# A change to a kernel

A Trainium2 kernel in raw Bass. Each change is traced through the code before it is run; then its result is given, and at the end why.

## The inputs

From the reference program:

~~~python
kernel_name = 'mk_gnn_preln_d1_gnn_r64_26ff06'
~~~

The reference program's inputs, by name, type and shape:

~~~text
x: float32 [100000, 64]
src: int32 [25000]
dst: int32 [25000]
edge_attr_4: float32 [25000, 4]
L0_gnn_deg_hist: float32 [11]
L0_gnn_weight: float32 [1, 64, 64]
L0_gnn_W_e: float32 [3, 64]
L0_gnn_b_e: float32 [64]
L0_gnn_W_pre: float32 [192, 64]
L0_gnn_b_pre: float32 [64]
L0_gnn_W_post: float32 [832, 64]
L0_gnn_b_post: float32 [64]
L0_gnn_W_ih: float32 [192, 64]
L0_gnn_W_hh: float32 [192, 64]
L0_gnn_b_ih: float32 [192]
L0_gnn_b_hh: float32 [192]
~~~

## The kernel

This version passes the check below. Parts that the changes do not touch are left out, as marked.

~~~python
import concourse.bass as bass
from concourse import mybir
from contextlib import ExitStack
NODES, C, EDGES = 100000, 64, 25000
P = 128
BLOCKS = 25
GROUPS = 32
ROWS = P * GROUPS
STRIDE = (NODES - ROWS) // (BLOCKS - 1)
CHUNKS = 4
GC = GROUPS // CHUNKS
TILES = 8
EB = P * TILES
HALF = EB // 2
TH = TILES // 2
ALL_TILES = BLOCKS * TILES
EDGES_PADDED = BLOCKS * EB
RC = EDGES_PADDED // P
OUT_OF_RANGE = 1 << 20
BIG = 1.5e38
EPS = 1e-5
PARTS = 3
AR = 5
KEEP_ROW = PARTS * PARTS * AR
PER_STEP = 31
assert STRIDE * (BLOCKS - 1) + ROWS == NODES and EDGES <= EDGES_PADDED
class At:
    def __init__(self, j, off):
        self.j, self.off = j, off
    def times(self, per, plus=0):
        c = per * self.off + plus
        return c if self.j is None else self.j * (2 * per) + c
    def pair(self, per):
        c = per * (self.off // 2 + 1)
        return c if self.j is None else self.j * per + c
    def next(self, n=1):
        return At(self.j, self.off + n)
    @property
    def par(self):
        return self.off % 2
def wait(e, sem, value):
    if isinstance(value, int) and value <= 0:
        return
    e.wait_ge(sem, value)
def gnn_kernel(nc, x, gidx, key_l, next_l, key_r, prev_r, key_b, attr_r, ew_l, ident, w_t, w_pre, w_post,
               wih_t, whh_t, we_t, b_pre, b_post, bih_c, bhh_c, bih_r, bhh_r, deg_hist, out):
    f32, bf16, i32 = mybir.dt.float32, mybir.dt.bfloat16, mybir.dt.int32
    ALU, ACT, AX = mybir.AluOpType, mybir.ActivationFunctionType, mybir.AxisListType.X
    ctx = ExitStack()
    with ctx:
        def sb(name, shape, dt=f32):
            return ctx.enter_context(nc.sbuf_tensor(name, shape, dt))
        def pb(name, shape):
            return ctx.enter_context(nc.psum_tensor(name, shape, f32))
        def sem(name):
            return ctx.enter_context(nc.semaphore(name))
        cnt_rows = nc.dram_tensor("cnt_rows", (P, RC), f32, kind="Internal").ap()
        keep_rows = nc.dram_tensor("keep_rows", (P, RC), bf16, kind="Internal").ap()
        attr_rows = nc.dram_tensor("attr_rows", (PARTS * AR, P, RC), bf16, kind="Internal").ap()
        wau_rows = nc.dram_tensor("wau_rows", (AR, PARTS, C), bf16, kind="Internal").ap()
        bias_rows = nc.dram_tensor("bias_rows", (1, PARTS, 4 * C), bf16, kind="Internal").ap()
        GIDX = sb("GIDX", [P, ALL_TILES * 2], i32)
        SIDX = sb("SIDX", [P, ALL_TILES], i32)
        COEFS = sb("COEFS", [P, ALL_TILES, 4])
        ID = sb("ID", [P, P])
        DW = sb("DW", [P, 4, P])
        DB = sb("DB", [P, 4])
        QW = sb("QW", [P, P])
        WAUG = sb("WAUG", [P, P], bf16)
        SELK = sb("SELK", [P, P], bf16)
        OW1 = sb("OW1", [P, 3 * C])
        OW2 = sb("OW2", [P, 3 * C])
        SW = sb("SW", [P, 4 * C])
        SBIAS = sb("SBIAS", [P, 2, 4 * C], bf16)
        ONESB = sb("ONESB", [P, P], bf16)
        ATT = [sb(f"ATT{i}", [P, EB], bf16) for i in range(2)]
        X = [sb(f"X{i}", [P, GROUPS, C]) for i in range(2)]
        XN = [sb(f"XN{i}", [P, GROUPS, C]) for i in range(2)]
        SQ = sb("SQ", [P, GROUPS, C])
        HT = [sb(f"HT{i}", [P, 512]) for i in range(2)]
        SR = [sb(f"SR{i}", [P, 512]) for i in range(2)]
        SZ = [sb(f"SZ{i}", [P, 512]) for i in range(2)]
        T = sb("T", [P, 512])
        U = [sb(f"U{i}", [P, 512]) for i in range(2)]
        NN = [sb(f"NN{i}", [P, 512]) for i in range(2)]
        D = sb("D", [P, 512])
        Y = [sb(f"Y{i}", [P, 512]) for i in range(2)]
        SUM = sb("SUM", [P, GROUPS + 2 * TILES])
        MEAN = sb("MEAN", [P, GROUPS + 2 * TILES])
        SSQ = sb("SSQ", [P, GROUPS + 2 * TILES])
        VAR = sb("VAR", [P, GROUPS + 2 * TILES])
        RSTD = sb("RSTD", [P, GROUPS + 2 * TILES])
        IX = [sb(f"IX{i}", [P, 2 * TILES], i32) for i in range(2)]
        XG = [sb(f"XG{i}", [P, TILES, 2, C]) for i in range(2)]
        EC = sb("EC", [P, TILES, 2, C])
        ESQ = sb("ESQ", [P, TILES * 2, C])
        HS = sb("HS", [P, TILES, C])
        V = sb("V", [P, TILES, 2 * C])
        HO = [sb(f"HO{i}", [P, TILES, 2 * C]) for i in range(2)]
        XD = [sb(f"XD{i}", [P, TILES, C]) for i in range(2)]
        COEF = [sb(f"COEF{i}", [P, TILES, 4]) for i in range(2)]
        VTS = sb("VTS", [P, EB])
        H = sb("H", [P, HALF])
        CAP = sb("CAP", [P, HALF])
        S = sb("S", [P, EB])
        MX = [sb(f"MX{i}", [P, EB]) for i in range(2)]
        MS = sb("MS", [P, TILES, 2 * C])
        M2 = sb("M2", [P, TILES, C])
        MST = sb("MST", [P, EB])
        T1 = sb("T1", [P, TH, 2 * C])
        OS = sb("OS", [P, TH, C])
        HOT = sb("HOT", [P, EB])
        RZ = sb("RZ", [P, TILES, 2 * C])
        TG = sb("TG", [P, TH, C])
        UG = sb("UG", [P, TILES, C])
        NG = sb("NG", [P, TILES, C])
        DG = sb("DG", [P, TILES, C])
        RES = [sb(f"RES{i}", [P, TILES, C]) for i in range(2)]
        SIX = [sb(f"SIX{i}", [P, TILES], i32) for i in range(2)]
        TIN = pb("TIN", [P, 512])
        TOUT = pb("TOUT", [P, 512])
        GATE = pb("GATE", [P, 4, 512])
        EP = pb("EP", [P, EB])
        EPT = EP[:, :].rearrange("p (t c) -> p t c", c=2 * C)
        EPW = EP[:, :].rearrange("p (t c) -> p t c", c=4 * C)
        KL = sb("KL", [P, ALL_TILES], i32)
        NL = sb("NL", [P, ALL_TILES], i32)
        KR = sb("KR", [P, RC], i32)
        PR = sb("PR", [P, RC], i32)
        spare = XN[1][:, :, :].rearrange("p g c -> p (g c)")
        AR_IN = spare[:, 0:4 * RC].rearrange("p (k c) -> p k c", k=4)
        EW = sb("EW", [P, ALL_TILES])
        W0 = sb("W0", [P, ALL_TILES])
        W1 = sb("W1", [P, ALL_TILES])
        W2 = sb("W2", [P, ALL_TILES])
        IDX = sb("IDX", [P, RC])
        KEEP = sb("KEEP", [P, RC], bf16)
        LOC = sb("LOC", [P, RC])
        CARRY = sb("CARRY", [1, P + 1])
        LAST = sb("LAST", [P, 1])
        CNT_R = sb("CNT_R", [P, RC])
        CNT_T = sb("CNT_T", [RC // 2, 2, P])
        AE = spare[:, 4 * RC:(4 + AR) * RC].rearrange("p (k c) -> p k c", k=AR)
        APART = X[1][:, :, :].rearrange("p g c -> p (g c)").bitcast(bf16)[:, 0:PARTS * AR * RC]\
            .rearrange("p (i k c) -> p i k c", i=PARTS, k=AR)
        ONE = sb("ONE", [P, 1])
        ZERO1 = sb("ZERO1", [P, 1])
        WT2 = sb("WT2", [C, 2, C])
        WPRE = sb("WPRE", [C, 3, C])
        WP0 = sb("WP0", [C, C])
        STDW = sb("STDW", [C, 3, C])
        WIHD = sb("WIHD", [C, 3, 2, C])
        WIH2 = sb("WIH2", [P, 3 * C])
        WHH2 = sb("WHH2", [P, 3 * C])
        WET = sb("WET", [C, 4])
        WAU = sb("WAU", [AR, C])
        WAUR = sb("WAUR", [AR, C])
        WAUP = sb("WAUP", [AR, PARTS, C], bf16)
        BPC = sb("BPC", [C, 1])
        BV = sb("BV", [C, 1])
        BIC = sb("BIC", [P, 3])
        BHC = sb("BHC", [P, 3])
        BIR = sb("BIR", [1, 3 * C])
        BHR = sb("BHR", [1, 3 * C])
        BROW = sb("BROW", [1, 4 * C])
        BRES = sb("BRES", [1, 4 * C])
        BPART = sb("BPART", [1, PARTS, 4 * C], bf16)
        DH = sb("DH", [P, 11])
        LDH = sb("LDH", [P, 11])
        AVG = sb("AVG", [P, 1])
        IAVG = sb("IAVG", [P, 1])
        LG = sb("LG", [P, ALL_TILES])
        ILG = sb("ILG", [P, ALL_TILES])
        NOEDGE = sb("NOEDGE", [P, 8])
        M1D = sb("M1D", [C, 2, C])
        names = """setup_loaded ident_loaded zeroed flags_made iota_made logs_ready split_saved split_loaded
            prep prep_ready cnt_saved cnt_loaded chain chain_act tables_ready
            x_loaded0 x_loaded1 stored0 stored1 blocks_final att_loaded0 att_loaded1
            td_done td_copied gates_done sig_r sig_z t_u tanh_d y_ready to_done out_done
            xc_ready ec_ready squares var_ready sd_ready norm_done xg_used
            vt_done vt_copied qk_done qk_evac scan_done st_done ms_read v_ready std_ready
            t2_done t2_copied o_done od_done t3_done t3_copied g_done sig_g gru_u tanh_g res_done
            gathered0 gathered1 scattered0 scattered1 index_copied index_seen""".split()
        q = {n: sem(n) for n in names}
        x_loaded, stored, att_loaded, gathered, scattered = (
            [q[n + "0"], q[n + "1"]] for n in ("x_loaded", "stored", "att_loaded", "gathered", "scattered"))
        def rows(t, start):
            return t[bass.ds(start, ROWS), :].rearrange("(p g) c -> p g c", p=P)
        loads = [
            (KR[:, :], key_r), (PR[:, :], prev_r), (AR_IN[:, :, :], attr_r), (KL[:, :], key_l), (NL[:, :], next_l),
            (GIDX[:, :], gidx), (EW[:, :], ew_l), (DH[:, :], deg_hist.partition_broadcast(P)),
            (WT2[:, 0, :], w_t), (WT2[:, 1, :], w_t),
            (WPRE[:, :, :], w_pre.rearrange("(a k) c -> k a c", k=C)), (WP0[:, :], w_post[0:C, :]),
            (WIH2[0:C, :], wih_t), (WIH2[C:P, :], wih_t), (WHH2[0:C, :], whh_t), (WHH2[C:P, :], whh_t),
            (WIHD[:, :, 0, :], wih_t.rearrange("k (g c) -> k g c", c=C)),
            (WIHD[:, :, 1, :], wih_t.rearrange("k (g c) -> k g c", c=C)),
            (WET[:, :], we_t), (WAU[AR - 1:AR, :], b_pre), (BPC[:, :], b_post),
            (BIC[0:C, :], bih_c), (BIC[C:P, :], bih_c), (BHC[0:C, :], bhh_c), (BHC[C:P, :], bhh_c),
            (BIR[:, :], bih_r), (BHR[:, :], bhh_r),
        ]
        for k in range(3):
            base = C + 4 * C * k
            cols = slice(C * k, C * k + C)
            loads += [(OW1[0:C, cols], w_post[base:base + C, :]), (OW1[C:P, cols], w_post[base + 3 * C:base + 4 * C, :]),
                      (OW2[0:C, cols], w_post[base + 2 * C:base + 3 * C, :]), (OW2[C:P, cols], w_post[base + C:base + 2 * C, :]),
                      (STDW[:, k, :], w_post[base + 3 * C:base + 4 * C, :])]
        SETUP_LOADS = 16 * len(loads)
        block = ctx.enter_context(nc.Block())
        @block.sync
        def _(sp):
            sp.dma_start(ID[:, :], ident).then_inc(q["ident_loaded"], 16)
            for to, of in loads:
                sp.dma_start(to, of).then_inc(q["setup_loaded"], 16)
            sp.dma_start(X[0][:, :, :], rows(x, 0)).then_inc(x_loaded[0], 16)
            sp.wait_ge(q["flags_made"], 1)
            sp.dma_start(keep_rows, KEEP[:, :]).then_inc(q["split_saved"], 16)
            sp.wait_ge(q["flags_made"], 2)
            sp.dma_start(attr_rows.rearrange("k p c -> p k c"), APART[:, :, :, :].rearrange("p i k c -> p (i k) c"))\
                .then_inc(q["split_saved"], 16)
            sp.wait_ge(q["flags_made"], 3)
            sp.dma_start(cnt_rows, CNT_R[:, :]).then_inc(q["cnt_saved"], 16)
            sp.wait_ge(q["cnt_saved"], 16)
            counts = cnt_rows.rearrange("p c -> (p c)").rearrange("(a t p) -> t a p", a=2, p=P)
            sp.dma_start(CNT_T[:, :, :], counts).then_inc(q["cnt_loaded"], 16)
            sp.wait_ge(q["flags_made"], 4)
            sp.dma_start(wau_rows, WAUP[:, :, :]).then_inc(q["split_saved"], 16)
            sp.wait_ge(q["flags_made"], 5)
            sp.dma_start(bias_rows, BPART[:, :, :]).then_inc(q["split_saved"], 16)
            sp.wait_ge(q["split_saved"], 64)
            sp.wait_ge(q["zeroed"], 1)
            n = 0
            for j in range(PARTS):
                for i in range(PARTS):
                    at = (j * PARTS + i) * AR
                    sp.dma_start(WAUG[at:at + AR, 0:C], wau_rows[:, j, :]).then_inc(q["split_loaded"], 16)
                    n += 1
            for a in range(2):
                sp.dma_start(SBIAS[0:PARTS, a, :], bias_rows[0, :, :]).then_inc(q["split_loaded"], 16)
                n += 1
            assert n == 11
            keep_flat = keep_rows.rearrange("p c -> (p c)").rearrange("(a n) -> a n", a=1)
            attr_flat = attr_rows.rearrange("k p c -> k (p c)")
            def load_attributes(b):
                start = b.times(EB)
                start = start if isinstance(start, int) else sp.snap(start)
                wait(sp, q["qk_done"], b.next(-1).times(2))
                for j in range(PARTS):
                    sp.dma_start(ATT[b.par][j * PARTS * AR:(j + 1) * PARTS * AR, :], attr_flat[:, bass.ds(start, EB)])\
                        .then_inc(att_loaded[b.par], 16)
                sp.dma_start(ATT[b.par][KEEP_ROW:KEEP_ROW + 1, :], keep_flat[:, bass.ds(start, EB)])\
                    .then_inc(att_loaded[b.par], 16)
            load_attributes(At(None, 0))
            def step(i, more=True):
                here = i.times(STRIDE)
                here = here if isinstance(here, int) else sp.snap(here)
                if i.j is not None or i.off > 0:
                    sp.wait_ge(stored[1 - i.par], i.next(-1).pair(16))
                    sp.sem_inc(q["blocks_final"], 1)
                if more:
                    then = i.next().times(STRIDE)
                    then = then if isinstance(then, int) else sp.snap(then)
                    sp.dma_start(X[1 - i.par][:, :, :], rows(x, then)).then_inc(x_loaded[1 - i.par], 16)
                    load_attributes(i.next())
# ... lines 264 to 266 left out
            step(At(None, 1))
            with sp.Fori(0, (BLOCKS - 3) // 2) as j:
                step(At(j, 2))
                step(At(j, 3))
            step(At(None, BLOCKS - 1), more=False)
            sp.wait_ge(stored[0], At(None, BLOCKS - 1).pair(16))
            sp.sem_inc(q["blocks_final"], 1)
        @block.gpsimd
        def _(pool):
            pool.memset(ATT[0][:, :], 0.0)
            pool.memset(ATT[1][:, :], 0.0)
            pool.memset(WAUG[:, :], 0.0)
            pool.memset(SBIAS[:, :, :], 0.0)
            pool.memset(ONESB[:, :], 1.0)
            pool.memset(SELK[:, :], 0.0)
            pool.memset(DW[:, :, :], 0.0)
            pool.memset(SW[:, :], 0.0)
            pool.memset(CARRY[:, :], 0.0)
            pool.memset(ONE[:, :], 1.0)
            pool.memset(ZERO1[:, :], 0.0).then_inc(q["zeroed"], 1)
            pool.wait_ge(q["zeroed"], 1)
            pool.affine_select(out=SELK[:, :], in_=SELK[:, :], compare_op=ALU.not_equal, fill=1.0, base=-KEEP_ROW,
                               pattern=[[0, P]], channel_multiplier=1)
            pool.iota(IDX[:, :], pattern=[[1, RC]], base=0, channel_multiplier=RC,
                      allow_small_or_imprecise_dtypes=True).then_inc(q["iota_made"], 1)
            pool.wait_ge(q["setup_loaded"], SETUP_LOADS)
            pool.wait_ge(q["tables_ready"], 1)
            bound = pool.to_reg(NODES - 1)
            def gather(b):
                at = b.times(2 * TILES)
                at = at if isinstance(at, int) else pool.snap(at)
                wait(pool, q["xg_used"], b.next(-1).times(1))
                pool.tensor_copy(IX[b.par][:, :], GIDX[:, bass.ds(at, 2 * TILES)]).then_inc(q["index_copied"], 1)
                wait(pool, q["index_copied"], copies(b, 0))
                pool.sem_inc(q["index_seen"], 1)
                for t in range(TILES):
                    for w in range(2):
                        pool.indirect_dma_start(
                            XG[b.par][:, t, w, :], None, x,
                            bass.IndirectOffsetOnAxis(IX[b.par][:, 2 * t + w:2 * t + w + 1], 0),
                            bounds_check=bound, oob_is_err=False).then_inc(gathered[b.par], 16)
            def copies(b, scatter):
                if scatter:
                    return b.times(2, 4)
                if b.j is None and b.off < 3:
                    return b.off + 1
                return b.times(2, -2)
            def scatter(b, last=False):
                at = b.times(TILES)
                at = at if isinstance(at, int) else pool.snap(at)
                wait(pool, scattered[b.par], b.next(-2).pair(16 * TILES))
                pool.wait_ge(q["res_done"], b.times(1, 1))
                pool.wait_ge(q["blocks_final"], BLOCKS if last else b.times(1, 2))
                pool.tensor_copy(SIX[b.par][:, :], SIDX[:, bass.ds(at, TILES)]).then_inc(q["index_copied"], 1)
                wait(pool, q["index_copied"], b.times(2, 5) if not last else b.off + BLOCKS + 1)
                pool.sem_inc(q["index_seen"], 1)
                for t in range(TILES):
                    pool.indirect_dma_start(
                        out, bass.IndirectOffsetOnAxis(SIX[b.par][:, t:t + 1], 0), RES[b.par][:, t, :], None,
                        bounds_check=bound, oob_is_err=False).then_inc(scattered[b.par], 16)
            gather(At(None, 0))
            gather(At(None, 1))
            gather(At(None, 2))
            for k in range(2):
                gather(At(None, 3 + k))
                scatter(At(None, k))
            with pool.Fori(0, (BLOCKS - 5) // 2) as j:
                for k in range(2):
                    gather(At(j, 5 + k))
                    scatter(At(j, 2 + k))
            scatter(At(None, BLOCKS - 3), last=True)
            scatter(At(None, BLOCKS - 2), last=True)
            scatter(At(None, BLOCKS - 1), last=True)
            for par in range(2):
                pool.wait_ge(scattered[par], 16 * TILES * ((BLOCKS + 1 - par) // 2))
        @block.vector
        def _(dve):
            done = [0]
            base = [At(None, 0), 0]
            def chained(ins):
                ins.then_inc(q["chain"], 1)
                done[0] += 1
            def settle():
                dve.wait_ge(q["chain"], base[0].times(PER_STEP, base[1] + done[0]))
            def link(ins):
                chained(ins)
                settle()
            tt, ts, stt, copy = dve.tensor_tensor, dve.tensor_scalar, dve.scalar_tensor_tensor, dve.tensor_copy
            dve.wait_ge(q["setup_loaded"], SETUP_LOADS)
            dve.wait_ge(q["iota_made"], 1)
            copy(W2[:, :], KR[:, :])
# ... lines 358 to 365 left out
            for i in range(PARTS):
                link(copy(APART[:, i, :, :], AE[:, :, :]))
                if i < PARTS - 1:
                    link(tt(AE[:, :, :], AE[:, :, :], APART[:, i, :, :], ALU.subtract))
            dve.sem_inc(q["flags_made"], 1)
            link(tt(W2[:, :], W2[:, :], IDX[:, :], ALU.mult))
            link(tt(W2[:, :], IDX[:, :], W2[:, :], ALU.subtract))
            link(dve.tensor_tensor_scan(LOC[:, :], W2[:, :], W2[:, :], 0.0, ALU.max, ALU.max))
            copy(LAST[:, :], LOC[:, RC - 1:RC]).then_inc(q["prep_ready"], 1)
            dve.wait_ge(q["prep"], 1)
            link(copy(LG[0:1, 0:P], GATE[0:1, 0, 0:P]))
            link(dve.tensor_tensor_scan(CARRY[:, 1:P + 1], LG[0:1, 0:P], LG[0:1, 0:P], 0.0, ALU.max, ALU.max))
            dve.sem_inc(q["prep_ready"], 1)
            dve.wait_ge(q["prep"], 2)
            link(copy(LAST[:, :], TIN[:, 0:1]))
            link(stt(W2[:, :], LOC[:, :], LAST[:, 0:1], IDX[:, :], ALU.max, ALU.subtract))
            ts(CNT_R[:, :], W2[:, :], -1.0, 1.0, ALU.mult, ALU.add).then_inc(q["flags_made"], 1)
            copy(W0[:, :], KL[:, :])
            link(copy(W1[:, :], NL[:, :]))
            link(tt(W1[:, :], W0[:, :], W1[:, :], ALU.is_equal))
            link(stt(W1[:, :], W1[:, :], float(OUT_OF_RANGE), W0[:, :], ALU.mult, ALU.add))
            link(copy(SIDX[:, :], W1[:, :]))
            dve.wait_ge(q["prep"], 3)
            copy(QW[0:C, 0:C], GATE[0:C, 1, 0:C])
            ts(QW[0:C, C:P], GATE[0:C, 1, 0:C], -1.0, None, ALU.mult)
            copy(QW[C:P, 0:C], GATE[C:P, 1, C:P])
            ts(QW[C:P, C:P], GATE[C:P, 1, C:P], -1.0, None, ALU.mult)
            copy(M1D[:, 0, :], GATE[0:C, 2, 0:C])
            copy(M1D[:, 1, :], GATE[0:C, 2, 0:C])
            copy(WAU[0:4, :], GATE[0:4, 3, 0:C])
            ts(OW2[C:P, :], OW2[C:P, :], -1.0, None, ALU.mult)
            tt(BIC[:, 0:2], BIC[:, 0:2], BHC[:, 0:2], ALU.add)
            tt(BROW[:, 0:2 * C], BIR[:, 0:2 * C], BHR[:, 0:2 * C], ALU.add)
            copy(BROW[:, 2 * C:3 * C], BHR[:, 2 * C:3 * C])
            link(copy(BROW[:, 3 * C:4 * C], BIR[:, 2 * C:3 * C]))
            tt(BROW[:, 0:2 * C], BROW[:, 0:2 * C], EP[0:1, 0:2 * C], ALU.add)
            tt(BROW[:, 3 * C:4 * C], BROW[:, 3 * C:4 * C], EP[0:1, 2 * C:3 * C], ALU.add)
            dve.wait_ge(q["logs_ready"], 1)
            link(dve.tensor_reduce(AVG[:, :], LDH[:, :], AX, ALU.add))
            link(ts(AVG[:, :], AVG[:, :], 1.0 / 11, None, ALU.mult))
            dve.reciprocal(IAVG[:, :], AVG[:, :])
# ... lines 407 to 411 left out
            link(dve.memset(NOEDGE[:, 0:1], EPS ** 0.5))
            dve.sem_inc(q["prep_ready"], 1)
            for i in range(PARTS):
                link(copy(WAUP[:, i, :], WAU[:, :] if i == 0 else WAUR[:, :]))
                if i < PARTS - 1:
                    link(tt(WAUR[:, :], WAU[:, :] if i == 0 else WAUR[:, :], WAUP[:, i, :], ALU.subtract))
            dve.sem_inc(q["flags_made"], 1)
            for i in range(PARTS):
                link(copy(BPART[:, i, :], BROW[:, :] if i == 0 else BRES[:, :]))
                if i < PARTS - 1:
                    link(tt(BRES[:, :], BROW[:, :] if i == 0 else BRES[:, :], BPART[:, i, :], ALU.subtract))
            dve.sem_inc(q["flags_made"], 1)
            dve.wait_ge(q["prep"], 4)
            link(tt(BV[:, :], TOUT[0:C, 0:1], BPC[:, :], ALU.add))
            dve.sem_inc(q["prep_ready"], 1)
            for g in range(2):
                for h in range(2):
# ... lines 429 to 448 left out
            link(copy(W0[:, RC // 2:RC], GATE[:, 0, P:P + RC // 2]))
            dve.sem_inc(q["prep_ready"], 1)
            copy(COEFS[:, :, 3], EW[:, :])
            dve.reciprocal(COEFS[:, :, 0], W0[:, :])
            dve.wait_ge(q["logs_ready"], 2)
# ... lines 454 to 456 left out
            link(tt(COEFS[:, :, 2], ILG[:, :], COEFS[:, :, 1], ALU.mult))
            dve.sem_inc(q["tables_ready"], 1)
            def spread(ap, n):
                return ap.unsqueeze(len(ap.shape)).to_broadcast(list(ap.shape) + [n])
            E0 = GROUPS
            E1 = GROUPS + 2 * TILES
            def centre(b):
                dve.wait_ge(x_loaded[b.par], b.pair(16))
                link(dve.tensor_reduce(SUM[:, 0:E0], X[b.par][:, :, :], AX, ALU.add))
                link(ts(MEAN[:, 0:E0], SUM[:, 0:E0], 1.0 / C, None, ALU.mult))
                wait(dve, q["td_done"], b.next(-1).times(CHUNKS))
# ... lines 468 to 470 left out
                xg = XG[b.par][:, :, :, :].rearrange("p t w c -> p (t w) c")
                link(dve.tensor_reduce(SUM[:, E0:E1], xg, AX, ALU.add))
                link(ts(MEAN[:, E0:E1], SUM[:, E0:E1], 1.0 / C, None, ALU.mult))
                tt(EC[:, :, :, :].rearrange("p t w c -> p (t w) c"), xg, spread(MEAN[:, E0:E1], C), ALU.subtract)\
                    .then_inc(q["ec_ready"], 1)
            def variance(b):
                dve.wait_ge(q["squares"], b.times(2, 1))
                dve.tensor_reduce(SSQ[:, 0:E0], SQ[:, :, :], AX, ALU.add)
                dve.wait_ge(q["squares"], b.times(2, 2))
                link(dve.tensor_reduce(SSQ[:, E0:E1], ESQ[:, :, :], AX, ALU.add))
                wait(dve, q["norm_done"], b.times(1))
                ts(VAR[:, :], SSQ[:, :], 1.0 / C, EPS, ALU.mult, ALU.add).then_inc(q["var_ready"], 1)
            def normalise(b):
                dve.wait_ge(q["sd_ready"], b.times(1, 1))
                link(dve.reciprocal(RSTD[:, :], VAR[:, :]))
                link(tt(XN[b.par][:, :, :], XN[b.par][:, :, :], spread(RSTD[:, 0:E0], C), ALU.mult))
                at = b.times(TILES)
                at = at if isinstance(at, int) else dve.snap(at)
                ts(COEF[b.par][:, :, :], COEFS[:, bass.ds(at, TILES), :], 1.0, None, ALU.mult)
                rs = RSTD[:, E0:E1].rearrange("p (t w) -> p t w", w=2)
                stt(HO[b.par][:, :, 0:C], EC[:, :, 0, :], 0.0, spread(rs[:, :, 0], C), ALU.max, ALU.mult)
                link(stt(HS[:, :, :], EC[:, :, 1, :], 0.0, spread(rs[:, :, 1], C), ALU.max, ALU.mult))
                copy(XD[b.par][:, :, :], XG[b.par][:, :, 0, :]).then_inc(q["xg_used"], 1)
                wait(dve, q["vt_done"], b.times(1))
# ... lines 495 to 497 left out
            def gate_n(i, c):
                dve.wait_ge(q["sig_r"], i.times(CHUNKS, c + 1))
                dve.wait_ge(q["gates_done"], i.times(4 * CHUNKS, 4 * c + 3))
                link(stt(T[:, :], GATE[:, 2, :], DB[:, 2:3], SR[c % 2][:, :], ALU.add, ALU.mult))
                dve.wait_ge(q["gates_done"], i.times(4 * CHUNKS, 4 * c + 4))
                wait(dve, q["tanh_d"], i.times(CHUNKS, c - 1))
                tt(U[c % 2][:, :], T[:, :], GATE[:, 3, :], ALU.add).then_inc(q["t_u"], 1)
            def mix(i, c):
                dve.wait_ge(q["tanh_d"], i.times(CHUNKS, c + 1))
                link(tt(D[:, :], HT[c % 2][:, :], NN[c % 2][:, :], ALU.subtract))
                dve.wait_ge(q["sig_z"], i.times(CHUNKS, c + 1))
                link(tt(D[:, :], D[:, :], SZ[c % 2][:, :], ALU.mult))
                wait(dve, q["to_done"], i.times(CHUNKS, c - 1))
                tt(Y[c % 2][:, :], D[:, :], NN[c % 2][:, :], ALU.add).then_inc(q["y_ready"], 1)
            def add_x(i, c):
                dve.wait_ge(q["to_done"], i.times(CHUNKS, c + 1))
                xs = X[i.par][:, GC * c:GC * c + GC, :].rearrange("p g c -> p (g c)")
                tt(xs, xs, TOUT[:, :], ALU.add).then_inc(q["out_done"], 1)
            def scan(i, h):
                cols = slice(HALF * h, HALF * h + HALF)
                dve.wait_ge(q["qk_evac"], i.times(2, h + 1))
                wait(dve, q["st_done"], i.times(1))
                wait(dve, q["o_done"], i.next(-1).times(2))
                first = h == 0 and i.j is None and i.off == 0
                before = EB - 1 if h == 0 else HALF - 1
                s0 = 0.0 if first else S[:, before:before + 1]
                m0 = -BIG if first else MX[i.par if h else 1 - i.par][:, before:before + 1]
                dve.tensor_tensor_scan(S[:, cols], EP[:, HALF:EB], H[:, :], s0, ALU.mult, ALU.add)
                dve.tensor_tensor_scan(MX[i.par][:, cols], CAP[:, :], EP[:, 0:HALF], m0, ALU.min, ALU.max)\
                    .then_inc(q["scan_done"], 1)
            def moments(i):
                dve.wait_ge(q["st_done"], i.times(1, 1))
                wait(dve, q["t2_done"], i.times(1))
                tt(MS[:, :, :], EPT, spread(COEF[i.par][:, :, 0], P), ALU.mult).then_inc(q["ms_read"], 1)
                dve.wait_ge(q["ms_read"], i.times(1, 1))
                link(tt(M2[:, :, :], MS[:, :, 0:C], MS[:, :, 0:C], ALU.mult))
                link(tt(MS[:, :, C:P], MS[:, :, C:P], M2[:, :, :], ALU.subtract))
                ts(MS[:, :, C:P], MS[:, :, C:P], 0.0, EPS, ALU.max, ALU.add).then_inc(q["v_ready"], 1)
            def post(b, h):
                tiles = slice(TH * h, TH * h + TH)
                dve.wait_ge(q["o_done"], b.times(2, h + 1))
                t1 = T1[:, :, :].rearrange("p t (k c) -> p t k c", k=2)
                scalers = spread(COEF[b.par][:, tiles, 1:3], C)
                link(tt(t1, EPW[:, :, C:3 * C].rearrange("p t (k c) -> p t k c", k=2), scalers, ALU.mult))
                link(tt(OS[:, :, :], T1[:, :, 0:C], T1[:, :, C:P], ALU.add))
                tt(HO[b.par][:, tiles, C:P], OS[:, :, :], EPW[:, :, 0:C], ALU.add).then_inc(q["od_done"], 1)
            def edge_gate_n(b, h):
                tiles = slice(TH * h, TH * h + TH)
                dve.wait_ge(q["sig_g"], b.times(2, h + 1))
                link(tt(TG[:, :, :], EPW[:, :, 2 * C:3 * C], RZ[:, tiles, 0:C], ALU.mult))
                tt(UG[:, tiles, :], TG[:, :, :], EPW[:, :, 3 * C:4 * C], ALU.add).then_inc(q["gru_u"], 1)
            def edge_mix(b):
                dve.wait_ge(q["tanh_g"], b.times(2, 2))
                wait(dve, scattered[b.par], b.next(-2).pair(16 * TILES)) if b.j is not None or b.off > 1 else None
                link(tt(DG[:, :, :], HO[b.par][:, :, 0:C], NG[:, :, :], ALU.subtract))
                link(tt(DG[:, :, :], DG[:, :, :], RZ[:, :, C:P], ALU.mult))
                link(tt(DG[:, :, :], DG[:, :, :], NG[:, :, :], ALU.add))
                tt(RES[b.par][:, :, :], DG[:, :, :], XD[b.par][:, :, :], ALU.add).then_inc(q["res_done"], 1)
            def step(i, new=True, old=True):
                p = i.next(-1)
                done[0] = 0
                gate_n(i, 0)
                scan(i, 0)
# ... lines 561 to 591 left out
            normalise(At(None, 0))
            base[1] = done[0]
            step(At(None, 0), old=False)
            at_one = base[1] + done[0]
            base[:] = [At(None, 1), at_one - PER_STEP]
            step(At(None, 1))
            assert done[0] == PER_STEP, done[0]
            with dve.Fori(0, (BLOCKS - 3) // 2) as j:
                for k in range(2):
                    base[0] = At(j, 2 + k)
                    step(At(j, 2 + k))
            base[0] = At(None, BLOCKS - 1)
            step(At(None, BLOCKS - 1), new=False)
            last = At(None, BLOCKS - 1)
            post(last, 0)
            post(last, 1)
# ... lines 608 to 611 left out
        def _(act):
            def act_on(out_, in_, func, **kw):
                return act.activation(out_, in_, func, **kw)
            act.wait_ge(q["setup_loaded"], SETUP_LOADS)
            act.wait_ge(q["zeroed"], 1)
            act_on(LDH[:, :], DH[:, :], ACT.Ln, bias=ONE[:, 0:1])
            act_on(NOEDGE[:, 3:4], ONE[:, :], ACT.Ln, bias=ONE[:, 0:1]).then_inc(q["logs_ready"], 1)
            act.wait_ge(q["prep_ready"], 5)
            act_on(LG[:, :], W0[:, :], ACT.Ln, bias=ONE[:, 0:1]).then_inc(q["logs_ready"], 1)
            def squares(b):
                act.wait_ge(q["xc_ready"], b.times(1, 1))
                wait(act, q["var_ready"], b.times(1))
                act_on(SQ[:, :, :], XN[b.par][:, :, :], ACT.Square).then_inc(q["squares"], 1)
                act.wait_ge(q["ec_ready"], b.times(1, 1))
                act_on(ESQ[:, :, :], EC[:, :, :, :].rearrange("p t w c -> p (t w) c"), ACT.Square)\
                    .then_inc(q["squares"], 1)
            def roots(i, new=True, cur=True):
                if cur:
                    act.wait_ge(q["v_ready"], i.times(1, 1))
                    act_on(MS[:, :, C:P], MS[:, :, C:P], ACT.Sqrt).then_inc(q["std_ready"], 1)
                if new:
                    b = i.next()
                    act.wait_ge(q["var_ready"], b.times(1, 1))
                    act_on(VAR[:, :], VAR[:, :], ACT.Sqrt).then_inc(q["sd_ready"], 1)
            def take_h(i, c):
                act.wait_ge(q["td_done"], i.times(CHUNKS, c + 1))
                wait(act, q["gates_done"], i.times(4 * CHUNKS, 4 * (c - 1)))
                wait(act, q["y_ready"], i.times(CHUNKS, c - 1))
                act_on(HT[c % 2][:, :], TIN[:, :], ACT.Relu).then_inc(q["td_copied"], 1)
            def gates_rz(i, c):
                act.wait_ge(q["gates_done"], i.times(4 * CHUNKS, 4 * c + 1))
                wait(act, q["t_u"], i.times(CHUNKS, c - 1))
                act_on(SR[c % 2][:, :], GATE[:, 0, :], ACT.Sigmoid, bias=DB[:, 0:1]).then_inc(q["sig_r"], 1)
                act.wait_ge(q["gates_done"], i.times(4 * CHUNKS, 4 * c + 2))
                wait(act, q["y_ready"], i.times(CHUNKS, c - 1))
                act_on(SZ[c % 2][:, :], GATE[:, 1, :], ACT.Sigmoid, bias=DB[:, 1:2]).then_inc(q["sig_z"], 1)
            def gate_n(i, c):
                act.wait_ge(q["t_u"], i.times(CHUNKS, c + 1))
                wait(act, q["y_ready"], i.times(CHUNKS, c - 1))
                act_on(NN[c % 2][:, :], U[c % 2][:, :], ACT.Tanh, bias=DB[:, 3:4]).then_inc(q["tanh_d"], 1)
            def messages(i, h):
                act.wait_ge(q["qk_done"], i.times(2, h + 1))
                wait(act, q["scan_done"], i.times(2, h))
                act_on(H[0:C, :], EP[0:C, 0:HALF], ACT.Copy)
                act_on(H[C:P, :], EP[C:P, 0:HALF], ACT.Square)
                act_on(CAP[:, :], EP[:, HALF:EB], ACT.Copy, scale=2 * BIG, bias=-BIG).then_inc(q["qk_evac"], 1)
            def edge_gates_rz(b, h):
                tiles = slice(TH * h, TH * h + TH)
                act.wait_ge(q["g_done"], b.times(2, h + 1))
                wait(act, q["res_done"], b.times(1))
                act_on(RZ[:, tiles, :], EPW[:, :, 0:2 * C], ACT.Sigmoid).then_inc(q["sig_g"], 1)
            def edge_gate_n(b, h):
                tiles = slice(TH * h, TH * h + TH)
                act.wait_ge(q["gru_u"], b.times(2, h + 1))
                act_on(NG[:, tiles, :], UG[:, tiles, :], ACT.Tanh).then_inc(q["tanh_g"], 1)
            def take_v(i):
                act.wait_ge(q["vt_done"], i.times(1, 1))
                wait(act, q["qk_done"], i.times(2))
                act_on(VTS[:, :], EP[:, :], ACT.Copy).then_inc(q["vt_copied"], 1)
            def take_moments(b):
                act.wait_ge(q["t2_done"], b.times(1, 1))
                wait(act, q["o_done"], b.times(2))
                act_on(MST[:, :], EP[:, :], ACT.Copy).then_inc(q["t2_copied"], 1)
            def take_ho(b):
                act.wait_ge(q["t3_done"], b.times(1, 1))
                wait(act, q["g_done"], b.times(2))
                act_on(HOT[:, :], EP[:, :], ACT.Copy).then_inc(q["t3_copied"], 1)
            def step(i, new=True, old=True):
                p = i.next(-1)
                take_h(i, 0)
# ... lines 682 to 708 left out
            squares(At(None, 0))
            roots(At(None, -1), cur=False)
            step(At(None, 0), old=False)
            step(At(None, 1))
            with act.Fori(0, (BLOCKS - 3) // 2) as j:
                step(At(j, 2))
                step(At(j, 3))
            last = At(None, BLOCKS - 1)
            step(last, new=False)
            take_moments(last)
            take_ho(last)
# ... lines 720 to 723 left out
        def _(pe):
# ... lines 725 to 727 left out
            pe.wait_ge(q["prep_ready"], 1)
            mm(GATE[0:1, 0, 0:P], LAST[:, :], ID[:, :], start=True, stop=True).then_inc(q["prep"], 1)
            pe.wait_ge(q["zeroed"], 1)
            pe.wait_ge(q["prep_ready"], 2)
            mm(TIN[:, 0:1], CARRY[0:1, 0:P], ONE[0:1, 0:1], start=True, stop=True).then_inc(q["prep"], 1)
            mm(GATE[:, 1, 0:P], WT2[:, :, :].rearrange("k a c -> k (a c)"),
               WPRE[:, 0:2, :].rearrange("k a c -> k (a c)"), start=True, stop=True)
            mm(GATE[0:C, 2, 0:C], WP0[:, :], WT2[:, 0, :], start=True, stop=True)
            mm(GATE[0:4, 3, 0:C], WET[:, :], WPRE[:, 2, :], start=True, stop=True)
            mm(EP[0:1, 0:3 * C], BPC[:, :], WIH2[0:C, :], start=True, stop=True).then_inc(q["prep"], 1)
            pe.wait_ge(q["prep_ready"], 3)
            mm(TIN[:, 0:3 * C], M1D[:, :, :].rearrange("k a c -> k (a c)"), WIH2[0:C, :], start=True, stop=True)
            for k in range(3):
                last = mm(TOUT[0:C, 0:1], STDW[:, k, :], NOEDGE[0:C, k:k + 1], start=k == 0, stop=k == 2)
            last.then_inc(q["prep"], 1)
            pe.wait_ge(q["prep_ready"], 4)
            for g in range(3):
                last = mm(EP[:, g:g + 1], WIHD[:, g, :, :].rearrange("k a c -> k (a c)"), BV[:, :], start=True, stop=True)
            last.then_inc(q["prep"], 1)
            pe.wait_ge(q["cnt_loaded"], 16)
# ... lines 748 to 751 left out
            def rows_in(i, c):
                pe.wait_ge(q["norm_done"], i.times(1, 1))
                wait(pe, q["td_copied"], i.times(CHUNKS, c))
                for k in range(4):
                    g = GC * c + 2 * k
                    last = tr(TIN[:, P * k:P * k + P], XN[i.par][:, g:g + 2, :].rearrange("p g c -> p (g c)"), ID[:, :])
                last.then_inc(q["td_done"], 1)
            def gates(i, c):
                pe.wait_ge(q["td_copied"], i.times(CHUNKS, c + 1))
                for g, free in enumerate((q["sig_r"], q["sig_z"], q["t_u"], q["t_u"])):
                    wait(pe, free, i.times(CHUNKS, c))
                    mm(GATE[:, g, :], DW[:, g, :], HT[c % 2][:, :], start=True, stop=True).then_inc(q["gates_done"], 1)
            def rows_out(i, c):
                pe.wait_ge(q["y_ready"], i.times(CHUNKS, c + 1))
                wait(pe, q["out_done"], i.times(CHUNKS, c))
                for k in range(4):
                    last = tr(TOUT[:, P * k:P * k + P], Y[c % 2][:, P * k:P * k + P], ID[:, :])
                last.then_inc(q["to_done"], 1)
            def tiles_turned(of, done_):
                for t in range(TILES):
                    last = tr(EPT[:, t, :], of[:, t, :], ID[:, :])
                last.then_inc(done_, 1)
            def turn_v(i):
                wait(pe, q["gru_u"], i.next(-1).times(2))
                tiles_turned(V, q["vt_done"])
            def turn_moments(b):
                pe.wait_ge(q["vt_copied"], b.times(1, 2) if b.j is not None or b.off < BLOCKS - 1 else BLOCKS)
                pe.wait_ge(q["std_ready"], b.times(1, 1))
                tiles_turned(MS, q["t2_done"])
            def messages(i, h):
                if h == 0:
                    pe.wait_ge(q["vt_copied"], i.times(1, 1))
                    wait(pe, q["t2_copied"], i.times(1))
                    pe.wait_ge(att_loaded[i.par], i.pair(16 * (PARTS + 1)))
                else:
                    wait(pe, q["od_done"], i.next(-1).times(2, 1))
                    pe.wait_ge(q["scan_done"], i.times(2, 1))
                cols = slice(HALF * h, HALF * h + HALF)
                att = ATT[i.par][:, cols]
                mm(EP[:, 0:HALF], QW[:, :], VTS[:, cols], start=True, stop=False)
                mm(EP[:, 0:HALF], WAUG[:, :], att, start=False, stop=True)
                mm(EP[:, HALF:EB], SELK[:, :], att, start=True, stop=True).then_inc(q["qk_done"], 1)
            def post(b, h, scans):
                pe.wait_ge(q["t2_copied"], b.times(1, 1))
                if scans is not None:
                    pe.wait_ge(q["scan_done"], scans.times(2, h + 1))
                elif h:
                    pe.wait_ge(q["od_done"], b.times(2, 1))
                for t in range(TH):
                    cols = slice(HALF * h + P * t, HALF * h + P * t + P)
                    mm(EPW[:, t, 0:3 * C], MST[:, cols], OW1[:, :], start=True, stop=False)
                    last = mm(EPW[:, t, 0:3 * C], MX[b.par][:, cols], OW2[:, :], start=False, stop=True)
                last.then_inc(q["o_done"], 1)
            def turn_sums(i):
                wait(pe, q["od_done"], i.times(2))
                pe.wait_ge(q["scan_done"], i.times(2, 2))
                for t in range(TILES):
                    last = tr(EPT[:, t, :], S[:, P * t:P * t + P], ID[:, :])
                last.then_inc(q["st_done"], 1)
            def turn_ho(b, sums):
                if sums is not None:
                    pe.wait_ge(q["ms_read"], sums.times(1, 1))
                pe.wait_ge(q["od_done"], b.times(2, 2))
                tiles_turned(HO[b.par], q["t3_done"])
            def edge_gates(b, h):
                pe.wait_ge(q["t3_copied"], b.times(1, 1))
                if h:
                    pe.wait_ge(q["gru_u"], b.times(2, 1))
                for a in range(2):
                    mm(EP[:, HALF * a:HALF * a + HALF], ONESB[:, :], SBIAS[:, :, :].rearrange("p a c -> p (a c)"),
                       start=True, stop=False, skip_group_check=True)
                    for t in (2 * a, 2 * a + 1):
                        cols = slice(HALF * h + P * t, HALF * h + P * t + P)
                        last = mm(EPW[:, t, :], HOT[:, cols], SW[:, :], start=False, stop=t % 2 == 1, skip_group_check=True)
                last.then_inc(q["g_done"], 1)
            def step(i, old=True):
                p = i.next(-1)
                rows_in(i, 0)
# ... lines 830 to 854 left out
                rows_out(i, 3)
            step(At(None, 0), old=False)
            step(At(None, 1))
            with pe.Fori(0, (BLOCKS - 3) // 2) as j:
                step(At(j, 2))
                step(At(j, 3))
            last = At(None, BLOCKS - 1)
            step(last)
            pe.wait_ge(q["ms_read"], BLOCKS)
            pe.wait_ge(q["gru_u"], 2 * (BLOCKS - 1))
            turn_moments(last)
            post(last, 0, None)
# ... lines 867 to 870 left out
def kernel(x, src, dst, edge_attr_4, L0_gnn_deg_hist, L0_gnn_weight, L0_gnn_W_e, L0_gnn_b_e, L0_gnn_W_pre, L0_gnn_b_pre,
           L0_gnn_W_post, L0_gnn_b_post, L0_gnn_W_ih, L0_gnn_W_hh, L0_gnn_b_ih, L0_gnn_b_hh):
    import numpy as np
    import concourse.bacc as bacc
    from concourse.bass_utils import run_bass_kernel_spmd
    x, src, dst, attr = (np.asarray(a) for a in (x, src, dst, edge_attr_4))
    pad = EDGES_PADDED - EDGES
    def padded(a, value):
        return np.concatenate([a, np.full((pad,) + a.shape[1:], value, a.dtype)])
    def by_tile(a):
        return a.reshape(ALL_TILES, P).T
    key = padded(dst, NODES)
    ends = np.full(1, NODES, dst.dtype), np.full(1, -1, dst.dtype)
    gidx = np.stack([by_tile(padded(dst, 0)), by_tile(padded(src, 0))], axis=2).reshape(P, 2 * ALL_TILES)
# ... lines 885 to 891 left out
        "ew_l": by_tile(attr[:, 3]), "ident": np.eye(P, dtype=np.float32),
# ... lines 893 to 901 left out
    args = {k: nc.dram_tensor("in_" + k, v.shape, mybir.dt.from_np(v.dtype), kind="ExternalInput").ap()
            for k, v in arrays.items()}
    out = nc.dram_tensor("out", (NODES, C), mybir.dt.float32, kind="ExternalOutput").ap()
# ... lines 905 to 908 left out
~~~

## The check

Each version is built for the chip and then run in the instruction-level simulator with its race detector on. The run must end, and the outputs must be finite and agree with the reference within bounds. A version can fail by a data race, a semaphore race, a deadlock, NaN or inf, wrong values, a read of memory that it has not written, or a refusal by the build. The simulator fills memory that was never written with NaN and refuses most reads of bytes that still belong to an earlier tile.

## Change 1, to the kernel above

~~~diff
--- before.py
+++ after.py
@@ -58,6 +58,8 @@
         keep_rows = nc.dram_tensor("keep_rows", (P, RC), bf16, kind="Internal").ap()
         attr_rows = nc.dram_tensor("attr_rows", (PARTS * AR, P, RC), bf16, kind="Internal").ap()
         wau_rows = nc.dram_tensor("wau_rows", (AR, PARTS, C), bf16, kind="Internal").ap()
+        late_cell = nc.dram_tensor("late_cell", (BLOCKS, 1), i32, kind="Internal").ap()
+        parked = nc.dram_tensor("parked", (BLOCKS, P, TILES * C), f32, kind="Internal").ap()
         bias_rows = nc.dram_tensor("bias_rows", (1, PARTS, 4 * C), bf16, kind="Internal").ap()
         GIDX = sb("GIDX", [P, ALL_TILES * 2], i32)
         SIDX = sb("SIDX", [P, ALL_TILES], i32)
@@ -133,6 +135,11 @@
         W0 = sb("W0", [P, ALL_TILES])
         W1 = sb("W1", [P, ALL_TILES])
         W2 = sb("W2", [P, ALL_TILES])
+        LATE = sb("LATE", [1, BLOCKS + 1], i32)
+        LATEC = sb("LATEC", [BLOCKS, 4])
+        LATEI = sb("LATEI", [BLOCKS, 1], i32)
+        KB = SQ[0:BLOCKS, :, :].rearrange("p g c -> p (g c)")[:, 0:EB].bitcast(i32)
+        KBF = SQ[0:BLOCKS, :, :].rearrange("p g c -> p (g c)")[:, EB:2 * EB]
         IDX = sb("IDX", [P, RC])
         KEEP = sb("KEEP", [P, RC], bf16)
         LOC = sb("LOC", [P, RC])
@@ -180,7 +187,7 @@
             xc_ready ec_ready squares var_ready sd_ready norm_done xg_used
             vt_done vt_copied qk_done qk_evac scan_done st_done ms_read v_ready std_ready
             t2_done t2_copied o_done od_done t3_done t3_copied g_done sig_g gru_u tanh_g res_done
-            gathered0 gathered1 scattered0 scattered1 index_copied index_seen""".split()
+            gathered0 gathered1 scattered0 scattered1 late_made late_saved late_loaded any_late park_loaded park_index park_done index_copied index_seen""".split()
         q = {n: sem(n) for n in names}
         x_loaded, stored, att_loaded, gathered, scattered = (
             [q[n + "0"], q[n + "1"]] for n in ("x_loaded", "stored", "att_loaded", "gathered", "scattered"))
@@ -188,7 +195,7 @@
             return t[bass.ds(start, ROWS), :].rearrange("(p g) c -> p g c", p=P)
         loads = [
             (KR[:, :], key_r), (PR[:, :], prev_r), (AR_IN[:, :, :], attr_r), (KL[:, :], key_l), (NL[:, :], next_l),
-            (GIDX[:, :], gidx), (EW[:, :], ew_l), (DH[:, :], deg_hist.partition_broadcast(P)),
+            (KB, key_b), (GIDX[:, :], gidx), (EW[:, :], ew_l), (DH[:, :], deg_hist.partition_broadcast(P)),
             (WT2[:, 0, :], w_t), (WT2[:, 1, :], w_t),
             (WPRE[:, :, :], w_pre.rearrange("(a k) c -> k a c", k=C)), (WP0[:, :], w_post[0:C, :]),
             (WIH2[0:C, :], wih_t), (WIH2[C:P, :], wih_t), (WHH2[0:C, :], whh_t), (WHH2[C:P, :], whh_t),
@@ -222,6 +229,10 @@
             sp.wait_ge(q["cnt_saved"], 16)
             counts = cnt_rows.rearrange("p c -> (p c)").rearrange("(a t p) -> t a p", a=2, p=P)
             sp.dma_start(CNT_T[:, :, :], counts).then_inc(q["cnt_loaded"], 16)
+            sp.wait_ge(q["late_made"], 1)
+            sp.dma_start(late_cell, LATEI[:, :]).then_inc(q["late_saved"], 16)
+            sp.wait_ge(q["late_saved"], 16)
+            sp.dma_start(LATE[0:1, 0:BLOCKS], late_cell.rearrange("b a -> a b")).then_inc(q["late_loaded"], 16)
             sp.wait_ge(q["flags_made"], 4)
             sp.dma_start(wau_rows, WAUP[:, :, :]).then_inc(q["split_saved"], 16)
             sp.wait_ge(q["flags_made"], 5)
@@ -288,10 +299,14 @@
             pool.affine_select(out=SELK[:, :], in_=SELK[:, :], compare_op=ALU.not_equal, fill=1.0, base=-KEEP_ROW,
                                pattern=[[0, P]], channel_multiplier=1)
             pool.iota(IDX[:, :], pattern=[[1, RC]], base=0, channel_multiplier=RC,
+                      allow_small_or_imprecise_dtypes=True)
+            pool.iota(LATEC[:, 1:2], pattern=[[1, 1]], base=2 * STRIDE, channel_multiplier=STRIDE,
                       allow_small_or_imprecise_dtypes=True).then_inc(q["iota_made"], 1)
             pool.wait_ge(q["setup_loaded"], SETUP_LOADS)
             pool.wait_ge(q["tables_ready"], 1)
+            pool.wait_ge(q["any_late"], 1)
             bound = pool.to_reg(NODES - 1)
+            any_late = pool.value_load(LATE[0:1, BLOCKS:BLOCKS + 1], min_val=0, max_val=1)
             def gather(b):
                 at = b.times(2 * TILES)
                 at = at if isinstance(at, int) else pool.snap(at)
@@ -320,10 +335,21 @@
                 pool.tensor_copy(SIX[b.par][:, :], SIDX[:, bass.ds(at, TILES)]).then_inc(q["index_copied"], 1)
                 wait(pool, q["index_copied"], b.times(2, 5) if not last else b.off + BLOCKS + 1)
                 pool.sem_inc(q["index_seen"], 1)
+                send(b)
+            def rows_to_out(index, results, done):
                 for t in range(TILES):
                     pool.indirect_dma_start(
-                        out, bass.IndirectOffsetOnAxis(SIX[b.par][:, t:t + 1], 0), RES[b.par][:, t, :], None,
-                        bounds_check=bound, oob_is_err=False).then_inc(scattered[b.par], 16)
+                        out, bass.IndirectOffsetOnAxis(index[:, t:t + 1], 0), results[:, t, :], None,
+                        bounds_check=bound, oob_is_err=False).then_inc(done, 16)
+            def send(b):
+                number = b.times(1)
+                number = number if isinstance(number, int) else pool.snap(number)
+                with pool.If(any_late > 0):
+                    pool.dma_start(parked[bass.ds(number, 1), :, :].rearrange("a p c -> p (a c)"),
+                                   RES[b.par][:, :, :].rearrange("p t c -> p (t c)")).then_inc(scattered[b.par], 16)
+                    pool.sem_inc(scattered[b.par], 16 * (TILES - 1))
+                with pool.Else():
+                    rows_to_out(SIX[b.par], RES[b.par], scattered[b.par])
             gather(At(None, 0))
             gather(At(None, 1))
             gather(At(None, 2))
@@ -339,6 +365,21 @@
             scatter(At(None, BLOCKS - 1), last=True)
             for par in range(2):
                 pool.wait_ge(scattered[par], 16 * TILES * ((BLOCKS + 1 - par) // 2))
+            with pool.If(any_late > 0):
+                with pool.Fori(0, BLOCKS) as b:
+                    at = pool.snap(b * TILES)
+                    pool.tensor_copy(SIX[0][:, :], SIDX[:, bass.ds(at, TILES)]).then_inc(q["park_index"], 1)
+                    pool.dma_start(RES[0][:, :, :].rearrange("p t c -> p (t c)"),
+                                   parked[bass.ds(b, 1), :, :].rearrange("a p c -> p (a c)")).then_inc(q["park_loaded"], 16)
+                    pool.wait_ge(q["park_index"], b + 1)
+                    pool.sem_inc(q["index_seen"], 1)
+                    pool.wait_ge(q["park_loaded"], b * 16 + 16)
+                    pool.sem_inc(q["index_seen"], 1)
+                    rows_to_out(SIX[0], RES[0], q["park_done"])
+                    pool.wait_ge(q["park_done"], b * (16 * TILES) + 16 * TILES)
+                    pool.sem_inc(q["index_seen"], 1)
+            with pool.Else():
+                pool.nop()
         @block.vector
         def _(dve):
             done = [0]
@@ -385,6 +426,12 @@
             link(tt(W1[:, :], W0[:, :], W1[:, :], ALU.is_equal))
             link(stt(W1[:, :], W1[:, :], float(OUT_OF_RANGE), W0[:, :], ALU.mult, ALU.add))
             link(copy(SIDX[:, :], W1[:, :]))
+            link(copy(KBF, KB))
+            link(dve.tensor_reduce(LATEC[:, 0:1], KBF, AX, ALU.max))
+            link(tt(LATEC[:, 2:3], LATEC[:, 0:1], LATEC[:, 1:2], ALU.is_ge))
+            copy(LATEI[:, :], LATEC[:, 2:3]).then_inc(q["late_made"], 1)
+            dve.wait_ge(q["late_loaded"], 16)
+            dve.tensor_reduce(LATE[:, BLOCKS:BLOCKS + 1], LATE[:, 0:BLOCKS - 3], AX, ALU.max).then_inc(q["any_late"], 1)
             dve.wait_ge(q["prep"], 3)
             copy(QW[0:C, 0:C], GATE[0:C, 1, 0:C])
             ts(QW[0:C, C:P], GATE[0:C, 1, 0:C], -1.0, None, ALU.mult)
~~~

### Trace

1. Hunks in the diff's order.
   - DRAM: new `late_cell` (25,1) i32 and `parked` (25,128,512) f32.
   - SBUF: new `LATE` [1,26] i32, `LATEC` [25,4] f32, `LATEI` [25,1] i32. `KB` and `KBF` are views of `SQ`, partitions 0-24, elements 0-1023 (as i32) and 1024-2047.
   - Seven semaphores: late_made, late_saved, late_loaded, any_late, park_loaded, park_index, park_done.
   - `loads` gains `(KB, key_b)`.
   - The sync queue writes `LATEI` to `late_cell`, then reads it back into `LATE[0:1, 0:25]`.
   - Pool: a second iota into `LATEC[:, 1:2]`, which now carries iota_made; a wait on any_late; a `value_load`.
   - Pool `scatter` calls `send`, which branches on `any_late`.
   - Pool tail: a branch with a loop over the parked blocks.
   - DVE: conversion, max, compare, and the flag reduction with any_late.

2. Space. The listed tensors add up to roughly 196 KiB per partition, against about 208 KiB usable by the Trainium skill's SBUF page. The growth is 124 bytes before padding. The 67 printed semaphore names become 74, under the 256 on the core, of which some are reserved. Neither limit is near.

3. Do `KB` and `KBF` fit inside `SQ`, and does anyone else own those bytes? `SQ` has 32*64 = 2048 words per partition; the two views take words 0-1023 and 1024-2047. The load counts in `SETUP_LOADS = 16 * len(loads)`, taken after the list is built, and DVE waits on that before any work. The next printed writer of `SQ` is ACT's `squares`, behind `act.wait_ge(q["xc_ready"], b.times(1, 1))`. That increment comes from `centre` (partly left out), traced after the preparation on DVE. The last read of `KBF` is the reduction, which is linked, so it is complete before DVE goes on.

4. Is the changed iota signal still good for `IDX`? The `IDX` iota lost its own increment; the `LATEC` iota carries it. The Trainium skill calls the GpSimd queue strict FIFO, each core in its own order, with completion once all eight cores are done. A core reaches the second iota only after its share of the first, so iota_made = 1 covers `IDX` on all partitions. `LATEC[:, 1:2]` is partition b = (b+2)*3996. Columns 0 and 2 are written by DVE and are disjoint.

5. DVE chain. `link(copy(KBF, KB))`, then a linked max into `LATEC[:, 0:1]`, then a linked `is_ge` into column 2, then the copy to `LATEI` with late_made. Each reader follows a settled writer. These three links raise `done[0]`; the later targets come from `base[1] = done[0]` and `at_one - PER_STEP`, so they move along, and the assertion concerns one step only. Node numbers up to 100000 are exact in fp32. All operands start at partition 0, in SBUF.

6. Does the round trip deadlock? Sync waits flags_made 1, 2, 3, then cnt_saved, then late_made 1. DVE makes flags_made 3 at the `CNT_R` line, before late_made, and stops on late_loaded 16. Sync needs only late_made and its own late_saved 16 for that; flags_made 4 is waited for afterwards, and DVE produces it afterwards. There is no cycle. PE's earlier prep increments depend on prep_ready 1 and 2, already sent.

7. Is the DRAM round trip ordered? The first DMA writes 25 words, then `sp.wait_ge(q["late_saved"], 16)` precedes the second, whose source `"b a -> a b"` is [1,25], matching `LATE[0:1, 0:BLOCKS]`. DVE waits the full 16, then reads columns 0-21 and writes column 25. That is disjoint from the DMA's columns 0-24. Every byte read was written.

8. Is an int32 `tensor_reduce` a refusal? The op is MAX, which accumulates nothing, and values are 0 or 1. The Trainium skill's int32 rejection concerns reads of the accumulator, and says nothing against this reduction. A builder rule on this cannot be excluded, but no line points to one.

9. Pool register. `pool.wait_ge(q["any_late"], 1)` precedes `value_load` of column 25, whose writer carries that increment. The wait follows tables_ready, which DVE sends later than any_late, so it adds no stall. The value lies within `min_val=0, max_val=1`.

10. Which branch runs? Block b is late when its greatest key is at least (b+2)*3996. Keys come from `padded(dst, NODES)`, 1024 per block; if edges are in dst order and spread evenly, block b ends near (b+1)*4096. Block 0: 4096 against 7992. Block 11: 49152 against 51948. Block 21: 90112 against 91908, a margin of 1796, several times the few hundred nodes of sampling spread. The padded keys fall in block 24, outside `0:BLOCKS - 3`. So the flag is expected to be 0, but both branches need to hold.

11. The Else branch. `rows_to_out(SIX[b.par], RES[b.par], scattered[b.par])` issues eight scatters of 16, so 128 per block, as before. The waits on res_done, blocks_final and index_copied stay ahead of the branch in `scatter`. For trips, b = 0 waits blocks_final 2, b = 12 waits 14, b = 22 to 24 wait 25. Blocks up to b+1 are stored by then, and every later block's store starts at row (b+2)*3996, the lateness limit, or above, so each ordinary scatter lands after the node stores it must follow.

12. The late branch's count, by the code's arithmetic alone: one DMA is to add 16, and `sem_inc(scattered, 16 * 7)` is to add 112. Could a wait pass early? At b = 2 the target is 128 and at most 112 exists without the DMA; all 16 are needed. The next block of the parity waits for the earlier total before it issues, so only one DMA is in flight on that semaphore. The final waits are 1664 and 1536, met exactly by 13 and 12 blocks.

13. Tail loop, if late. b = 0: copy into `SIX[0]`, load of `RES[0]`, waits 1 and 16, scatters, wait 128. b = 12: 13, 208, 1664. b = 24: 25, 400, 3200. Each trip drains before it overwrites `SIX[0]` or `RES[0]`. The `parked` writes were awaited through both `scattered` totals before the loop. All stores are final, since the last scatters waited for 25 blocks. Indices beyond the bound are dropped as before.

14. Remaining: `number` is snapped when symbolic, so `bass.ds(number, 1)` names one block; [128,512] matches on both sides. `index_seen` has no waiter in the printed lines. The definition of `key_b`'s array is left out; its use as a [25,1024] i32 source is not contradicted.

15. Weighing. No fault was followed to a failure. The riskiest new access is Pool's register read of `LATE[0:1, 25:26]`, closed by `pool.wait_ge(q["any_late"], 1)`; the alias of `KB` in `SQ` is closed by the xc_ready wait. What is left is a possible builder objection to the branch or the int32 reduction. The forecast is that the version passes.

Verdict before the run: it passes the check (chance of passing: 83 in 100).

### Result

The version passed the check.

## Why change 1 passed

A near version deadlocked:

~~~text
DeadlockException: Deadlock detected!
simulate(): machine quiescent with 61 timeline(s) still parked — deadlock:
  core 0 I-106: parked on SemWait { wait: SyncWait { sync_type: semaphore, id: 103, ant_name: Some("flags_made"), wait_mode: sem_ge_imm, wait_value: Some(4), wait_reg: None }, receive_overhead_ns: 0 }
  core 0 I-1805: parked on SemWait { wait: SyncWait { sync_type: semaphore, id: 109, ant_name: Some("prep_ready"), wait_mode: sem_ge_imm, wait_value: Some(5), wait_reg: None }, receive_overhead_ns: 8 }
[cut]
~~~

From that version to this one:

~~~diff
--- before.py
+++ after.py
@@ -230,4 +230,8 @@
             counts = cnt_rows.rearrange("p c -> (p c)").rearrange("(a t p) -> t a p", a=2, p=P)
             sp.dma_start(CNT_T[:, :, :], counts).then_inc(q["cnt_loaded"], 16)
+            sp.wait_ge(q["late_made"], 1)
+            sp.dma_start(late_cell, LATEI[:, :]).then_inc(q["late_saved"], 16)
+            sp.wait_ge(q["late_saved"], 16)
+            sp.dma_start(LATE[0:1, 0:BLOCKS], late_cell.rearrange("b a -> a b")).then_inc(q["late_loaded"], 16)
             sp.wait_ge(q["flags_made"], 4)
             sp.dma_start(wau_rows, WAUP[:, :, :]).then_inc(q["split_saved"], 16)
@@ -235,8 +239,4 @@
             sp.dma_start(bias_rows, BPART[:, :, :]).then_inc(q["split_saved"], 16)
             sp.wait_ge(q["split_saved"], 64)
-            sp.wait_ge(q["late_made"], 1)
-            sp.dma_start(late_cell, LATEI[:, :]).then_inc(q["late_saved"], 16)
-            sp.wait_ge(q["late_saved"], 16)
-            sp.dma_start(LATE[0:1, 0:BLOCKS], late_cell.rearrange("b a -> a b")).then_inc(q["late_loaded"], 16)
             sp.wait_ge(q["zeroed"], 1)
             n = 0
~~~

The riskiest place is the new handshake between the sync queue and the vector engine. DVE signals `late_made`, then stops at `dve.wait_ge(q["late_loaded"], 16)`, and only later reaches the `sem_inc` lines that bring `flags_made` to 4 and 5. The sync queue must therefore load `LATE` before its own `sp.wait_ge(q["flags_made"], 4)`. In this version it does: after flags_made 3 and the count reload it waits for `late_made` 1, saves `LATEI`, waits for `late_saved` 16 and issues the load.

In the near version the same four lines stood after `sp.wait_ge(q["split_saved"], 64)`, behind the waits for flags_made 4 and 5. Sync waited for DVE, and DVE for sync. The message shows I-106 parked on `flags_made` 4, likely the sync queue. I-1805 is parked on `prep_ready` 5, likely ACT's wait, since the third to fifth `prep_ready` increments all come after DVE's late_loaded wait. DVE's own parked wait is not in the printed part.

The deciding rule comes from the code: each queue stops at its wait, so the producer of the awaited increment must not sit behind a wait for something that the waiting queue sends only after its own wait. The DRAM round trip is ordered by `sp.wait_ge(q["late_saved"], 16)`, and the register read by `pool.wait_ge(q["any_late"], 1)`.

On a chip. No chip run of this version is shown, and a pass in the simulator leaves that open.

The trace in hindsight. The forecast was right. Step 6 decided it: it walked sync through flags_made 1, 2, 3 and late_made, and saw that flags_made 4 is awaited only afterwards. That is exactly the order the near version lacked.

One count in step 2 is false: "The 67 printed semaphore names become 74". The printed list has 65 names and becomes 72, still under the 256 on the core, of which some are reserved.

Step 3 leaned on the left-out part of `centre` for xc_ready, and step 10 on an assumed sorted, even `dst`. Step 14 left the `key_b` array to unseen lines. The result settles the doubts of steps 8 and 15: the int32 max and the branch are accepted by the build. Whether the late branch ran is not shown.

To carry over. When a change adds a round trip between two in-order queues, place the helper's half before any wait on that queue whose increment the waiting engine makes only after the round trip.
